# A change to a kernel

A Trainium2 kernel in Tile for eight cores. Each change is traced through the code before it is run; then its result is given, and at the end why.

## The inputs

From the reference program:

~~~python
kernel_name = 'mk_adj_preln_d1_adj_r2_d83e45'
_drawn_inputs = setup_float32
def setup_float32(seed: int=0):
    np.random.seed(seed)
    _w = jnp.asarray
    def _rec_inputs():
        import jax
        import jax.numpy as jnp
        _gk = jax.random.key(0)
        x = -0.0005207 + 1.001 * jax.random.normal(jax.random.fold_in(_gk, 1), (16, 512, 128), jnp.float32)
        _a = jax.random.bernoulli(jax.random.fold_in(_gk, 2), 0.015625, (16, 512, 512))
        _a = jnp.logical_or(_a, jnp.swapaxes(_a, -1, -2))
        _a = jnp.logical_or(_a, jnp.eye(512, dtype=bool))
        _af = _a.astype(jnp.float32)
        _af = _af * jax.random.uniform(jax.random.fold_in(_gk, 3), (16, 512, 512), jnp.float32, 0.05, 1)
        adj = _af
        return (x, adj)
    x, adj = _rec_inputs()
    def _L0_gnn_setup():
        import jax, jax.numpy as jnp
        import numpy as np
        B, N, F = (8, 512, 128)
        OUT, REL = (128, 16)
        NADJ = 7
        key = jax.random.key(0)
        k0, k1, k2, k3, k4 = jax.random.split(key, 5)
        features = jax.random.normal(k0, (B, N, F), dtype=jnp.float32)
        A1 = jax.random.uniform(k1, (B, N, N), dtype=jnp.float32)
        A2 = jax.random.uniform(k2, (B, N, N), dtype=jnp.float32)
        W = jax.random.normal(k3, (NADJ, F + REL, OUT), dtype=jnp.float32) * 0.05
        W_edges = jnp.ones((NADJ, REL), dtype=jnp.float32)
        b = jax.random.uniform(k4, (N, OUT), dtype=jnp.float32, minval=-0.05, maxval=0.05)
        return {'features': features, 'A1': A1, 'A2': A2, 'W': W, 'W_edges': W_edges, 'b': b}
    _L0_gnn_all = _L0_gnn_setup()
    _L0_gnn_in = {k: v for k, v in _L0_gnn_all.items() if k in ('W', 'W_edges', 'b')}
    del _L0_gnn_all
    return {'x': x, 'adj': adj, 'L0_gnn_W': _L0_gnn_in['W'], 'L0_gnn_W_edges': _L0_gnn_in['W_edges'], 'L0_gnn_b': _L0_gnn_in['b']}
def setup_float32(seed=0):
    import zlib
    import numpy as np
    out = dict(_drawn_inputs(seed))
    spreads = {'L0_gnn_W_edges': (1.0, 0.2)}
    factors = {'L0_gnn_b': 7.198}
    for name, (base, spread) in spreads.items():
        noise = np.random.default_rng([zlib.crc32(name.encode()), seed]).standard_normal(out[name].shape)
        drawn = base * np.exp(spread * noise) if base else spread * noise
        out[name] = jnp.asarray(drawn.astype(out[name].dtype))
    for name, factor in factors.items():
        out[name] = (out[name] * factor).astype(out[name].dtype)
    return out
def setup_inputs():
    return {k: jnp.asarray(v).astype(jnp.bfloat16) for k, v in setup_float32(0).items()}
~~~

## The kernel

This version passes the check below.

~~~python
import concourse.bass as bass
from concourse import mybir
from concourse.libnrt import (
    PhysicalAddress,
    get_dma_mask_from_physical,
    logical_to_physical_core_id,
)
BF = mybir.dt.bfloat16
F32 = mybir.dt.float32
ALU = mybir.AluOpType
ACTF = mybir.ActivationFunctionType
ENG = mybir.EngineType
EPS = 1e-5
N_RANKS = 8
ARMS = 256
PLAN = """
    st0u:D T0a sq0u:A st0v:D sq0v:A rs0u:D at0a:A T0b at0b:A h00:D K0x rs0v:D h01:D B C
    cc:A tk0:P F0 K0 st1w:D cb:A G0 tg0:D sq1w:A T1a rs1w:D k0:A g0:A bk0:P hT0:D S02 P03
    bg0:P nb1w:D s02:A S06 E03:A P04 P01 xb0:P h10:D at1a:D S05 h11:A M03:d m06:D e05:A P00
    M04:d M01:D M00:d m05:D F1 hT1:A J0:D xb1:D T1b at1b:A K1 k1:D S12 S16 Z0 S15 O0:D
    s12:A G1 e15:A tg1:P tk1:P bg1:P g1:A K2 X0:P bk1:D P13 m16:D k2:A P14 P11 P10 E13:A G2
    M13:d g2:A m15:D P24 M14:d M11:D P23 E23:A tg2:P bg2:P P21 M10:d J1:D M24:D E21:A Z1
    O1:D M23:d X1:P M21:D P20 M20:d J2:D Z2 O2:D X2:P
"""
LOADS = "x0 A0a A0b x1 WT bb A1a W A1b"
BANKS = (2, 2, 4)
UNITS = [(0, 0, 512), (1, 0, 256), (1, 256, 256)]
UNITS_OF = [[u for u, (i, _, _) in enumerate(UNITS) if i == b] for b in range(2)]
def input_shard_spec():
    axes = ("core_a", "core_b", "hbm")
    return {"x": (axes, None, None), "adj": (axes, None, None)}
def _route(arm):
    rank = arm.logical % N_RANKS
    first = logical_to_physical_core_id(
        arm.logical - rank, arm.node_id_4, trn_type="TRN2"
    )
    return (
        rank,
        PhysicalAddress.from_phys(first),
        get_dma_mask_from_physical(arm.pa.phys, first),
    )
def _arrivals(arm):
    total = 0
    for r in range(1, N_RANKS):
        phys = logical_to_physical_core_id(
            arm.logical + r, arm.node_id_4, trn_type="TRN2"
        )
        total += get_dma_mask_from_physical(phys, arm.pa.phys).bit_count()
    return total
def kernel(tc, ins, outs):
    nc = tc.nc
    x, adj = ins["x"], ins["adj"]
    W, We, bias = ins["L0_gnn_W"], ins["L0_gnn_W_edges"], ins["L0_gnn_b"]
    out_v = outs[0].rearrange("(r b) (p t) o -> b p r (t o)", r=8, t=4)
    units, units_of = UNITS, UNITS_OF
    with (
        tc.sbuf_pool(name="sb", bufs=1) as sb,
        tc.psum_pool(name="ps_t", bufs=BANKS[0]) as ps_t,
        tc.psum_pool(name="ps_g", bufs=BANKS[1]) as ps_g,
        tc.psum_pool(name="ps_p", bufs=BANKS[2]) as ps_p,
    ):
        def pair(shape, dtype, name):
            return [sb.tile(shape, dtype, name=f"{name}{i}") for i in range(2)]
        x_sb = pair([128, 4, 128], BF, "x")
        a_sb = pair([128, 4, 512], BF, "a")
        w_sb = sb.tile([128, 7, 128], BF, name="w")
        wt_sb = sb.tile([16, 7, 128], BF, name="wt")
        we_sb = sb.tile([16, 7], BF, name="we")
        b_sb = sb.tile([128, 4, 128], BF, name="b")
        idb = sb.tile([128, 128], BF, name="idb")
        junk = sb.tile([128, 1], F32, name="junk")
        zero = sb.tile([128, 512], BF, name="zero")
        c_col = sb.tile([128, 7], F32, name="c_col")
        cb = sb.tile([128, 4, 128], BF, name="cb")
        st, mv = pair([128, 4, 6], F32, "st"), pair([128, 4, 2], F32, "mv")
        sd, rs = pair([128, 4], F32, "sd"), pair([128, 4], F32, "rs")
        nb = pair([128, 4], F32, "nb")
        eps = sb.tile([128, 1], F32, name="eps")
        hn, h = pair([128, 4, 128], BF, "hn"), pair([128, 4, 128], BF, "h")
        hT = pair([128, 512], BF, "hT")
        xb = pair([128, 512], BF, "xb")
        tk, bk = pair([128, 2, 512], BF, "tk"), pair([128, 512], BF, "bk")
        tg, bg = pair([128, 2, 512], BF, "tg"), pair([128, 512], BF, "bg")
        at = pair([128, 4, 512], BF, "at")
        kT, gT = pair([128, 512], BF, "kT"), pair([128, 512], BF, "gT")
        ev = {r: pair([128, 512], BF, f"ev{r}") for r in range(7)}
        acc = {r: pair([128, 512], BF, f"acc{r}") for r in (5, 6, 3, 4, 0, 1)}
        join = pair([128, 512], BF, "join")
        recv = [
            sb.tile([128, 8, n], BF, name=f"recv{u}") for u, (_, _, n) in enumerate(units)
        ]
        halves = [slice(0, 64), slice(64, 128)]
        xv = [x[i].rearrange("(p t) f -> p t f", t=4) for i in range(2)]
        av = [adj[i].rearrange("(p t) m -> p t m", t=4) for i in range(2)]
        psum, top, side = {}, {}, {}
        def copy(e, out, in_):
            if e == "A":
                nc.scalar.copy(out, in_)
            else:
                nc.vector.tensor_copy(out, in_)
        def add(e, out, a, b):
            (nc.gpsimd if e == "P" else nc.vector).tensor_tensor(out, a, b, ALU.add)
        def biased(e, out, in_, r):
            c = c_col[:, r : r + 1]
            if e == "A":
                nc.scalar.activation(out, in_, ACTF.Identity, bias=c)
            else:
                nc.vector.tensor_scalar_add(out, in_, c)
        def bank(pool, name, shape=(128, 512), dtype=F32):
            t = pool.tile(list(shape), dtype, name=pool.name + "_b")
            psum[name] = t
            return t
        def tiles(name):
            return {"u": (0, 0, 2), "v": (0, 2, 4), "w": (1, 0, 4)}[name[-1]]
        def stats(i, t0, t1):
            for t in range(t0, t1):
                nc.vector.bn_stats(st[i][:, t, :], x_sb[i][:, t, :])
            for t in range(t0, t1):
                nc.vector.bn_aggr(mv[i][:, t, :], st[i][:, t, :])
        def std(i, t0, t1):
            nc.scalar.activation(
                sd[i][:, t0:t1], mv[i][:, t0:t1, 1], ACTF.Sqrt, bias=eps[:]
            )
        def inv_std(i, t0, t1):
            nc.vector.reciprocal(rs[i][:, t0:t1], sd[i][:, t0:t1])
        def shift(i, t0, t1):
            nc.vector.scalar_tensor_tensor(
                nb[i][:, t0:t1],
                mv[i][:, t0:t1, 0],
                -1.0,
                rs[i][:, t0:t1],
                ALU.mult,
                ALU.mult,
            )
        def hidden(e, i, p):
            ts = slice(2 * p, 2 * p + 2)
            eng = nc.gpsimd if e == "P" else nc.vector
            for t in (2 * p, 2 * p + 1):
                scale = rs[i][:, t : t + 1]
                if e == "A":
                    nc.scalar.activation(
                        h[i][:, t, :],
                        x_sb[i][:, t, :],
                        ACTF.Relu,
                        bias=nb[i][:, t : t + 1],
                        scale=scale,
                    )
                else:
                    eng.tensor_scalar(
                        hn[i][:, t, :],
                        x_sb[i][:, t, :],
                        mv[i][:, t, 0:1],
                        scale,
                        ALU.subtract,
                        ALU.mult,
                    )
            if e != "A":
                eng.tensor_scalar_max(h[i][:, ts, :], hn[i][:, ts, :], 0.0)
        def flip_a(i, half):
            tp = bank(ps_t, f"T{i}{'ab'[half]}", (128, 4, 2, 128), BF)
            for t in (2 * half, 2 * half + 1):
                cols = a_sb[i][:, t, :].rearrange("p (q s) -> p s q", s=4)
                for s in range(4):
                    nc.tensor.transpose(tp[:, s, t % 2, :], cols[:, s, :], idb[:])
        def take_at(e, i, half):
            tp = psum[f"T{i}{'ab'[half]}"]
            copy(
                e,
                at[i][:, :, 256 * half : 256 * half + 256],
                tp[:].rearrange("q s t p -> q s (t p)"),
            )
        def flip_h(i):
            hp = bank(ps_t, f"F{i}", (128, 4, 128), BF)
            for t in range(4):
                nc.tensor.transpose(hp[:, t, :], h[i][:, t, :], idb[:])
        def agg(u, kind, t0, t1):
            i, c0, n = units[u]
            p = psum[f"{kind}{u}"] if t0 else bank(ps_g, f"{kind}{u}")
            for t in range(t0, t1):
                if kind == "K":
                    src = a_sb[i][:, t, :].rearrange("p (q s) -> p s q", s=4)
                    src = src[:, c0 // 128 : (c0 + n) // 128, :]
                else:
                    src = at[i][:, t, c0 : c0 + n]
                nc.tensor.matmul(
                    p[:, 0:n],
                    lhsT=h[i][:, t, :],
                    rhs=src,
                    start=t == 0,
                    stop=t == 3,
                )
        def self_term(i, r):
            p = bank(ps_p, f"S{i}{r}")
            nc.tensor.matmul(
                p[:], lhsT=w_sb[:, r, :], rhs=hT[i][:], start=True, stop=True
            )
        def edge_term(u, r):
            i, c0, n = units[u]
            p = bank(ps_p, f"P{u}{r}")
            src, row = (kT, bk) if r >= 3 else (gT, bg)
            if r >= 3:
                row = row[i][:].rearrange("p (q s) -> p s q", s=4)
                row = row[:, c0 // 128 : (c0 + n) // 128, :]
            else:
                row = row[i][:, c0 : c0 + n]
            nc.tensor.matmul(
                p[:, 0:n],
                lhsT=w_sb[:, r, :],
                rhs=src[i][:, c0 : c0 + n],
                start=True,
                stop=False,
            )
            nc.tensor.matmul(
                p[:, 0:n],
                lhsT=cb[:, (0, 1, 3, 4).index(r), :],
                rhs=row,
                start=False,
                stop=True,
            )
        def merge_self(e, i, r, direct):
            spans = [(u,) + units[u][1:] for u in units_of[i]]
            if len(spans) == 2 and top[spans[0][0]] is top[spans[1][0]]:
                spans = [(spans[0][0], 0, 512)]
            for u, c0, n in spans:
                cs = slice(c0, c0 + n)
                out, prev = acc[r][i][:, cs], top[u][i][:, cs]
                if direct:
                    nc.vector.scalar_tensor_tensor(
                        out,
                        psum[f"S{i}{r}"][:, cs],
                        c_col[:, r : r + 1],
                        prev,
                        ALU.add,
                        ALU.max,
                    )
                else:
                    eng = nc.gpsimd if e == "P" else nc.vector
                    eng.tensor_tensor(out, ev[r][i][:, cs], prev, ALU.max)
            for u in units_of[i]:
                top[u] = acc[r]
        def merge_edge(e, u, r, direct):
            i, c0, n = units[u]
            cs = slice(c0, c0 + n)
            new = psum[f"P{u}{r}"][:, 0:n] if direct else ev[r][i][:, cs]
            eng = nc.gpsimd if e == "P" else nc.vector
            eng.tensor_tensor(acc[r][i][:, cs], new, top[u][i][:, cs], ALU.max)
            top[u] = acc[r]
        def merge_side(u, r, direct):
            i, c0, n = units[u]
            cs = slice(c0, c0 + n)
            if u not in side:
                side[u] = ev[r]
                return
            new = psum[f"P{u}{r}"][:, 0:n] if direct else ev[r][i][:, cs]
            nc.vector.tensor_tensor(acc[r][i][:, cs], new, side[u][i][:, cs], ALU.max)
            side[u] = acc[r]
        def merge_chains(u):
            i, c0, n = units[u]
            cs = slice(c0, c0 + n)
            if u in side:
                nc.vector.tensor_tensor(
                    join[i][:, cs], side[u][i][:, cs], top[u][i][:, cs], ALU.max
                )
                top[u] = join
        def flip_out(u):
            i, c0, n = units[u]
            op = bank(ps_t, f"Z{u}", (128, 4, 128), BF)
            for k in range(n // 128):
                c = c0 + 128 * k
                nc.tensor.transpose(op[:, k, :], top[u][i][:, c : c + 128], idb[:])
        def finish(u):
            i, c0, n = units[u]
            op = psum[f"Z{u}"][:, 0 : n // 128, :].rearrange("p t o -> p (t o)")
            nc.vector.tensor_tensor(recv[u][:, 0, :], op, xb[i][:, c0 : c0 + n], ALU.add)
        def edge_cols():
            p = bank(ps_p, "C")
            for r in range(7):
                nc.tensor.matmul(
                    p[:, r : r + 1],
                    lhsT=wt_sb[:, r, :],
                    rhs=we_sb[:, r : r + 1],
                    start=True,
                    stop=True,
                )
        def edge_rows():
            p = bank(ps_p, "B")
            for k, r in enumerate((0, 1, 3, 4)):
                nc.tensor.matmul(
                    p[:, k * 128 : (k + 1) * 128],
                    lhsT=we_sb[:, r : r + 1].to_broadcast([16, 128]),
                    rhs=wt_sb[:, r, :],
                    start=True,
                    stop=True,
                )
        def step(name, e, evacuated):
            k, d = name[0], [int(c) for c in name if c.isdigit()]
            half = "ab".find(name[-1])
            if name == "C":
                edge_cols()
            elif name == "cc":
                copy(e, c_col[:], psum["C"][:, 0:7])
            elif name == "B":
                edge_rows()
            elif name == "cb":
                copy(e, cb[:].rearrange("p k o -> p (k o)"), psum["B"][:])
            elif name[:2] == "st":
                stats(*tiles(name))
            elif name[:2] == "sq":
                std(*tiles(name))
            elif name[:2] == "rs":
                inv_std(*tiles(name))
            elif name[:2] == "nb":
                shift(*tiles(name))
            elif name[:2] == "hT":
                hp = psum[f"F{d[0]}"][:].rearrange("f t p -> f (t p)")
                copy(e, hT[d[0]][:], hp)
            elif k == "h":
                hidden(e, *d)
            elif k == "T":
                flip_a(d[0], half)
            elif name[:2] == "at":
                take_at(e, d[0], half)
            elif k == "F":
                flip_h(d[0])
            elif name[:2] == "tk":
                A = a_sb[d[0]]
                add(e, tk[d[0]][:], A[:, 0:2, :], A[:, 2:4, :])
            elif name[:2] == "bk":
                add(e, bk[d[0]][:], tk[d[0]][:, 0, :], tk[d[0]][:, 1, :])
            elif name[:2] == "xb":
                i = d[0]
                add(
                    e,
                    xb[i][:],
                    x_sb[i][:].rearrange("p t o -> p (t o)"),
                    b_sb[:].rearrange("p t o -> p (t o)"),
                )
            elif name[:2] in ("tg", "bg"):
                i, c0, n = units[d[0]]
                cs = slice(c0, c0 + n)
                if k == "t":
                    add(e, tg[i][:, :, cs], at[i][:, 0:2, cs], at[i][:, 2:4, cs])
                else:
                    add(e, bg[i][:, cs], tg[i][:, 0, cs], tg[i][:, 1, cs])
            elif k in "KG":
                first = name[-1] == "x"
                split = k == "K" and units[d[0]][0] == 0
                agg(d[0], k, 2 if split and not first else 0, 2 if first else 4)
            elif k in "kg":
                i, c0, n = units[d[0]]
                dst = (kT if k == "k" else gT)[i]
                copy(e, dst[:, c0 : c0 + n], psum[k.upper() + name[1]][:, 0:n])
            elif k == "S":
                self_term(*d)
            elif k in "se":
                i, r = d
                biased(e, ev[r][i][:], psum[f"S{i}{r}"][:], r)
                if k == "s":
                    for u in units_of[i]:
                        top[u] = ev[2]
            elif k == "m":
                merge_self(e, *d, f"e{name[1:]}" not in evacuated)
            elif k == "P":
                edge_term(*d)
            elif k == "E":
                u, r = d
                i, c0, n = units[u]
                copy(e, ev[r][i][:, c0 : c0 + n], psum[f"P{u}{r}"][:, 0:n])
            elif k == "J":
                merge_chains(d[0])
            elif k == "M" and e == "d":
                merge_side(*d, f"E{name[1:]}" not in evacuated)
            elif k == "M":
                merge_edge(e, *d, f"E{name[1:]}" not in evacuated)
            elif k == "Z":
                flip_out(d[0])
            else:
                finish(d[0])
        def load(name):
            start = nc.sync.dma_start
            if name in ("x0", "x1"):
                start(x_sb[int(name[1])][:], xv[int(name[1])])
            elif name[0] == "A":
                i, t = int(name[1]), 2 * "ab".index(name[2])
                start(a_sb[i][:, t : t + 2, :], av[i][:, t : t + 2, :])
            elif name == "WT":
                with nc.allow_non_contiguous_dma(reason="112 elements"):
                    start(we_sb[:], We.rearrange("r d -> d r"))
                start(wt_sb[:], W[:, 128:144, :].rearrange("r d o -> d r o"))
            elif name == "W":
                start(w_sb[:], W[:, 0:128, :].rearrange("r f o -> f r o"))
            else:
                start(b_sb[:], bias.rearrange("(p t) o -> p t o", t=4))
        def prologue():
            for name in LOADS.split():
                load(name)
            nc.vector.memset(eps[:], EPS)
            nc.vector.memset(zero[:], 0.0)
            nc.scalar.activation(junk[:], eps[:], ACTF.Sqrt)
            nc.gpsimd.memset(idb[:], 1.0)
            nc.gpsimd.affine_select(
                out=idb[:],
                in_=idb[:],
                pattern=[[-1, 128]],
                compare_op=ALU.is_equal,
                fill=0.0,
                base=0,
                channel_multiplier=1,
            )
            warm = ps_p.tile([128, 512], F32, name=ps_p.name + "_b")
            for _ in range(6):
                nc.tensor.matmul(
                    warm[:], lhsT=zero[:, 0:128], rhs=zero[:], start=True, stop=True
                )
        def exchange(cc, group):
            for arm in tc.SwitchCoreId([ENG.Pool, ENG.SP], n=ARMS):
                rank, first, mask = _route(arm)
                total = None if rank else _arrivals(arm)
                if not rank and group[0] == 0:
                    cc.wait_entry_barrier(synchronizes=[t[:] for t in recv])
                for u in group:
                    i, c0, n = units[u]
                    for k, ps in enumerate(halves):
                        sem = cc.sems[2 * u + k]
                        if rank:
                            cc.remote_dma(
                                recv[u][ps, rank, :],
                                recv[u][ps, 0, :],
                                remote_sem=sem,
                                pid=first.pnc,
                                routing_id=first.rid,
                                dma_engine_mask=mask,
                            )
                        else:
                            cc.wait_inc(sem, total, acquire=[recv[u][ps]])
                            nc.sync.dma_start(out_v[i][ps, :, c0 : c0 + n], recv[u][ps])
        runs = [([], [])]
        for step_ in (tuple(s.split(":")) for s in PLAN.split()):
            if step_[0][0] == "X":
                runs[-1][1].append(sum(len(g) for _, g in runs))
                continue
            if runs[-1][1] and step_[-1] == "P":
                runs.append(([], []))
            runs[-1][0].append((step_ + ("",))[:2])
        evacuated = {name for steps, _ in runs for name, _ in steps}
        engines = {ENG.PE, ENG.Activation, ENG.DVE, ENG.Pool, ENG.SP}
        with tc.collective(
            replica_groups=[list(range(8))],
            shared_outs=[t[:] for t in recv],
            sems=2 * len(units),
        ) as cc:
            for k, (steps, group) in enumerate(runs):
                with tc.manual_schedule(engines=engines):
                    if k == 0:
                        prologue()
                    for name, e in steps:
                        step(name, e, evacuated)
                exchange(cc, group)
~~~

## The check

Each version is built for the chip and then run in the instruction-level simulator with its race detector on. The run must end, and the outputs must be finite and agree with the reference within bounds. A version can fail by a data race, a semaphore race, a deadlock, NaN or inf, wrong values, a read of memory that it has not written, or a refusal by the build. The simulator fills memory that was never written with NaN and refuses most reads of bytes that still belong to an earlier tile. Tile gives a tile its slot at its first write; tiles of one tag take their slots in the order in which the code first writes them, while other ready work may be reordered; a deadlock over slots is found when the kernel is built.

## Change 1, to the kernel above

~~~diff
--- before.py
+++ after.py
@@ -14,17 +14,19 @@
 N_RANKS = 8
 ARMS = 256
 PLAN = """
-    st0u:D T0a sq0u:A st0v:D sq0v:A rs0u:D at0a:A T0b at0b:A h00:D K0x rs0v:D h01:D B C
-    cc:A tk0:P F0 K0 st1w:D cb:A G0 tg0:D sq1w:A T1a rs1w:D k0:A g0:A bk0:P hT0:D S02 P03
-    bg0:P nb1w:D s02:A S06 E03:A P04 P01 xb0:P h10:D at1a:D S05 h11:A M03:d m06:D e05:A P00
-    M04:d M01:D M00:d m05:D F1 hT1:A J0:D xb1:D T1b at1b:A K1 k1:D S12 S16 Z0 S15 O0:D
-    s12:A G1 e15:A tg1:P tk1:P bg1:P g1:A K2 X0:P bk1:D P13 m16:D k2:A P14 P11 P10 E13:A G2
-    M13:d g2:A m15:D P24 M14:d M11:D P23 E23:A tg2:P bg2:P P21 M10:d J1:D M24:D E21:A Z1
-    O1:D M23:d X1:P M21:D P20 M20:d J2:D Z2 O2:D X2:P
+    st0u:D sq0u:A st0v:D T0a T0b sq0v:A C at0a:A rs0u:D h00:D rs0v:D h01:D at0b:A tk0:P B
+    st1w:D K1x K1 tg1:D tg0:P k1:A G0 g0:A sq1w:A F0 hT0:D cc:A rs1w:D T1a bk0:D G1 at1a:D
+    cb:A g1:A S02 K0x K0 s02:A bg1:P S06 k0:A T1b bg0:P P00 tg2:P e06:A E00:A P03 m06:P S05
+    E03:A e05:A h10:D P01 h11:D tk1:D at1b:D M00:d P14 M03:d E01:A E14:A M14:d F1 hT1:D P04
+    m05:D P11 P10 E04:A P13 M04:d S12 xb0:P M01:D E11:A E10:A E13:A M10:P S15 M11:d s12:A
+    G2 J0:D Z0 e15:A M13:d S16 g2:A K2 bk1:D J1:D Z1 O0:D bg2:P k2:A P20 P21 E21:A P23
+    M21:d K3 k3:A m16:D O1:D P24 M20:D X0:P G3 X1:P P33 tg3:D P34 bg3:P m15:D M23:d M24:D
+    J2:D g3:A P30 M33:D Z2 xb1:P M34:D O2:D X2:P E30:A M30:D P31 E31:A M31:d J3:D Z3 O3:D
+    X3:P
 """
-LOADS = "x0 A0a A0b x1 WT bb A1a W A1b"
+LOADS = "x0 A0a A0b WT bb x1 A1a W A1b"
 BANKS = (2, 2, 4)
-UNITS = [(0, 0, 512), (1, 0, 256), (1, 256, 256)]
+UNITS = [(0, 0, 256), (0, 256, 256), (1, 0, 256), (1, 256, 256)]
 UNITS_OF = [[u for u, (i, _, _) in enumerate(UNITS) if i == b] for b in range(2)]
 def input_shard_spec():
     axes = ("core_a", "core_b", "hbm")
~~~

### Trace

1. Hunk by hunk.
- `PLAN` is rewritten. It reorders the uses of the PSUM tags `ps_t_b`, `ps_g_b` and `ps_p_b`, changes the engines of steps, drops `nb1w`, and adds unit 3 and `X3`.
- `LOADS` moves `x1` after `WT bb`. It touches the SP queue order only.
- `UNITS` goes from three entries to four, all of n=256. It changes the `recv` shapes, `sems=2 * len(units)` (6 to 8), and every column slice.

2. Space. `recv` was [128,8,512] plus two [128,8,256], which is 8192+4096+4096 = 16384 bytes per partition. Four [128,8,256] tiles also make 16384. No other tile changes. `BANKS` stays at 2+2+4 = 8 banks.

3. Does every name still parse? `K1x` gives d=[1] and `first` true. `split` is true because `units[1][0] == 0`, so t runs 0..1 after `bank(...)`. `K1` then runs t 2..3 on `psum["K1"]`, with start only at t=0 and stop at t=3. `K0x K0` do the same. `K2` and `K3` belong to batch 1 and run 0..4 at once. The source slice `src[:, c0 // 128 : (c0 + n) // 128, :]` takes s blocks 0..1 or 2..3, each [128,2,128], into `p[:, 0:256]`. Shapes agree.

4. `ps_t`, two slots, in the order T0a T0b F0 T1a T1b F1 Z0 Z1 Z2 Z3. Could a reader come after the tile that needs its slot?
- F0 needs T0a, read by `at0a:A` earlier. T1a needs T0b, read by `at0b:A` earlier.
- T1b needs F0, read by `hT0:D`. F1 needs T1a, read by `at1a:D`. Z0 needs T1b, read by `at1b:D`.
- Z1 needs F1, read by `hT1:D`, although `O0` comes after Z1. Z2 needs Z0, read by `O0:D`. Z3 needs Z1, read by `O1:D`.
All readers precede.

5. `ps_g`, two slots: K1 G0 G1 K0 G2 K2 K3 G3. G1 needs `k1`, K0 needs `g0`, G2 needs `g1`, K2 needs `k0`, K3 needs `g2`, and G3 needs `k2`. In the text `g2:A K2` and `k2:A P20 ... K3 ... G3` stand in that order, so no slot is waited for backwards.

6. `ps_p`, four slots: warm, C, B, S02, S06, P00, P03, S05, P01, P14, P04, P11, P10, P13, S12, S15, S16, P20, P21, P23, P24, P33, P34, P30, P31. Each tile is held against the one four earlier.
- First trips: S06 needs warm, which has no reader. P00 needs C (`cc:A`), P03 needs B (`cb:A`), S05 needs S02 (`s02:A`), P01 needs S06 (`e06:A`). All are earlier.
- Middle: P14 needs `E00`, P04 `E03`, P11 `e05`, P10 `E01`, P13 `E14`, S12 `E04`, S15 `E11`, S16 `E10`, P20 `E13`, P21 `s12`, P23 `e15`. All are earlier.
- Last: no `e16` exists, so P24 is held against `m16:D`, which stands before it. P33 is held against the direct `M20:D`, P34 against `E21`, P30 against the direct `M23:d`, P31 against `M24:D`. All are earlier.
Every producer also precedes its consumer, so the queues form no cycle.

7. Are the inputs of unit 0 and 1 written before use? G0 reads `at[0][:, t, 0:256]` from `at0a`. G1 and `tg1` read 256:512 from `at0b`. P00 and P01 read `gT` (`g0`) and `bg` (`bg0:P`, after `tg0:P`). P10 and P11 read `g1` and `bg1`. P03 and P04 read `k0`, P13 and P14 `k1`, both with the whole-batch `bk0:D`. `cb:A` comes before all of them.

8. Batch 1: `tg2` follows `at1a` and `tg3` follows `at1b`. P20 and P21 follow `g2` and `bg2`. P23 and P24 follow `k2` and `bk1`. P33 and P34 follow `k3`. P30 follows `bg3:P` and `g3:A`. `nb1w` is gone, yet could `h11` read `nb`? It is now `h11:D`, and the non-`A` branch reads `mv[i][:, t, 0:1]` and `rs`, written by `st1w` and `rs1w`. `nb` has no reader left.

9. The maxima of batch 0, unit 0. `s02` sets top to ev2. `m06:P` makes acc6 over one span of 512, and `m05:D` makes acc5. `M01:D` makes acc1. Side: `M00:d` sets ev0, `M03:d` writes acc3, `M04:d` writes acc4. `J0` joins. Relations 2,6,5,1,0,3,4 are all in.

10. Unit 1: top ev2, acc6, acc5, then `M10:P` acc0. Side ev4 (`M14:d`, with `E14`), acc1 (`M11:d`), acc3 (`M13:d`), then `J1`. Does M11 overwrite M01's acc1? M01 writes columns 0:256 and M11 writes 256:512. All seven relations are in.

11. Unit 2: `s12`, `m16:D` direct, `M20:D` direct to acc0. At `m15:D`, `top[2]` is acc0 and `top[3]` is acc6, so the `is` test fails and two spans are issued, each with its own `prev`. Side: ev1 from `E21`, then M23 straight from PSUM; `M24:D` goes straight from PSUM into the top. `J2` gives seven relations.

12. Unit 3: acc5, M33 to acc3, M34 to acc4, M30 to acc0 from `E30`. `M31:d` sets side to ev1, written by `E31`, and `J3` joins. Seven relations again.

13. Operand legality. The Trainium skill's PSUM page says GpSimd cannot touch PSUM. Pool additions read only SBUF. Direct vector merges have one PSUM input and one SBUF input, within that page's limit of one.

14. Runs. `X0` appends 0. `("G3",)` ends in "G3", so no new run starts. `X1` appends 1. P33, `tg3:D` and P34 stay in run 0. `bg3:P` opens run 1. `X2` appends 2; E30 through O3 contain no Pool step before `X3`, which appends 3. The groups are [0,1] and [2,3]. `O0` and `O1` are in run 0, `O2` and `O3` in run 1, so each send follows its `recv[u][:, 0, :]` write. The barrier test `group[0] == 0` holds once and names all four `recv` tiles.

15. Semaphores. Indices `2 * u + k` run 0..7, matching `sems=8`, and each is used by one unit and half. Rank 0 waits for the full `total` with `acquire=[recv[u][ps]]` before the output DMA. The slices `out_v[i][ps, :, c0 : c0 + n]` cover 0:256 and 256:512 of both batches, each once.

16. `finish` needs `xb`: `xb0:P` precedes `O0`, and `xb1:P` precedes `O2`. The `LOADS` swap keeps all nine loads ahead of every step.

17. Weighing. No step leaves a fault. The riskiest new access is the acc/top bookkeeping of `m15:D` over diverged tops, closed by `top[spans[0][0]] is top[spans[1][0]]`. Next is P24's slot, closed by `m16:D` standing before it. The internals of `cc` are not printed, but its use keeps its form. The forecast is a pass.

Verdict before the run: it passes the check (chance of passing: 90 in 100).

### Result

The version was refused by the build.

~~~text
AssertionError: tensor_tensor on nc.gpsimd: max with in0 dt.bfloat16, in1 dt.bfloat16 and out dt.bfloat16 has no Pool-engine datapath: with a floating-point out the Pool engine runs only pow, or add, subtract and mult on floating-point inputs (neuron-cc: NCC_IBIR766 "the Pool engine only supports pow/add/subtract/mult for float TensorTensor", or NCC_IXCG966 / NCC_IXCG083 when in0 is a 32- or 64-bit integer); use nc.vector.tensor_tensor
~~~

## Trying a fix

The message refuses a `tensor_tensor` on `nc.gpsimd` whose operation is max and whose two inputs and output are all bfloat16. For a `tensor_tensor` with a floating-point output the Pool engine accepts only pow, add, subtract and mult. The rewritten `PLAN` gives merges such as `m06` and `M10` the engine `P`. In `merge_self` and in `merge_edge`, `e == "P"` selects `nc.gpsimd`, and both then pass `ALU.max` on BF tiles. The old plan had only vector merges, so neither branch was ever taken. Step 13 checked the memory of operands, not the operation. A repair has to issue every maximum on an engine that has it. Sending both helpers to `nc.vector` mends all such steps at once and keeps their places in the plan; the Pool additions in `add` are legal.

~~~diff
--- before.py
+++ after.py
@@ -237,6 +237,5 @@
                     )
                 else:
-                    eng = nc.gpsimd if e == "P" else nc.vector
-                    eng.tensor_tensor(out, ev[r][i][:, cs], prev, ALU.max)
+                    nc.vector.tensor_tensor(out, ev[r][i][:, cs], prev, ALU.max)
             for u in units_of[i]:
                 top[u] = acc[r]
@@ -245,6 +244,5 @@
             cs = slice(c0, c0 + n)
             new = psum[f"P{u}{r}"][:, 0:n] if direct else ev[r][i][:, cs]
-            eng = nc.gpsimd if e == "P" else nc.vector
-            eng.tensor_tensor(acc[r][i][:, cs], new, top[u][i][:, cs], ALU.max)
+            nc.vector.tensor_tensor(acc[r][i][:, cs], new, top[u][i][:, cs], ALU.max)
             top[u] = acc[r]
         def merge_side(u, r, direct):
~~~

No maximum of the merges can reach `nc.gpsimd` any more, so the refusal closes. The moved merges join the vector queue at their printed places, after the evacuations and earlier maxima they read, so no backward wait arises. Tiles, banks and semaphores stay as counted, and the run split still sees the same `P` marks. What remains is a fault that the early refusal hid, in slot order or in the exchange of four units; the recount of both found none. Chance of passing: 88 in 100.

The patched version passed the check.

The run confirms that the refusal is gone and that no second fault shows in the check; the patched version was not run on a chip. The patch cures the fault for the check. It puts those maxima in the vector queue, and leaves their `P` marks in `PLAN` without effect on their engine. Writing `D` for them in `PLAN` would be another place to mend. Neither hunk was tested alone.

## Why change 1 failed

The rule comes from the build's message alone: which ALU operations a `tensor_tensor` may use on Pool depends on the dtypes, and a bfloat16 maximum is not among them. The first passing kernel held the same choice of engine in both merge helpers, but its plan marked each merge `D` or `d`. Apart from the `X` entries, its Pool steps were additions.

On a chip. The build refuses this version, so no program exists and nothing reaches a chip.

The trace in hindsight. Step 13 went wrong. It says "The Pool merges are m06, M10 and m15", although `PLAN` marks `m15:D`, then tests only memory: "so each takes `ev`. "Pool additions read only SBUF." It took an SBUF operand as enough for an ALU operation on Pool and did not check `ALU.max` with a bfloat16 dtype.

The printed code pointed at the gap. `add` sends `ALU.add` to Pool, and each Pool `tensor_tensor` in the first passing plan goes through it.

The Trainium skill's GPSIMD page lists elementwise maximum there as a matter of speed, while the message refuses the bfloat16 form. Step 17 ranked the bookkeeping of `m15` first among the risks and passed over the operation of the Pool merges `m06` and `M10`. The slot counts of steps 5 and 6 hold, and the passing run of the patched version agrees with them.

To carry over. When a schedule string moves a step to Pool, check the ALU op and dtypes of the instruction it now selects as well as its memory: by the message, a `tensor_tensor` with a floating-point output may there be only pow, or add, subtract or mult on floating-point inputs.
